# A change to a kernel

A Trainium2 kernel in raw Bass. Each change is traced through the code before it is run; then its result is given, and at the end why.

## The inputs

From the reference program:

~~~python
kernel_name = 'mk_dlrm_tower_d1_rec_r8_8e6c21'
~~~

The reference program's inputs, by name, type and shape:

~~~text
r_dense_features: float32 [2048, 128]
ids: int32 [2048, 26]
tbl_0: float32 [12500, 128]
tbl_1: float32 [1250, 128]
tbl_2: float32 [12500, 128]
tbl_3: float32 [125000, 128]
tbl_4: float32 [12500, 128]
tbl_5: float32 [12500, 128]
tbl_6: float32 [1000, 128]
tbl_7: float32 [1250, 128]
tbl_8: float32 [1250, 128]
tbl_9: float32 [1000, 128]
tbl_10: float32 [1250, 128]
tbl_11: float32 [12500, 128]
tbl_12: float32 [1250, 128]
tbl_13: float32 [12500, 128]
tbl_14: float32 [12500, 128]
tbl_15: float32 [1000, 128]
tbl_16: float32 [1000, 128]
tbl_17: float32 [1000, 128]
tbl_18: float32 [1000, 128]
tbl_19: float32 [12500, 128]
tbl_20: float32 [1000, 128]
tbl_21: float32 [1250, 128]
tbl_22: float32 [1000, 128]
tbl_23: float32 [1250, 128]
tbl_24: float32 [1250, 128]
tbl_25: float32 [1000, 128]
W_top1: float32 [607, 512]
b_top1: float32 [512]
W_top2: float32 [512, 256]
b_top2: float32 [256]
W_top3: float32 [256, 1]
~~~

## The kernel

This version passes the check below. Parts that the changes do not touch are left out, as marked.

~~~python
from collections import namedtuple
from contextlib import ExitStack
import concourse.bass as bass
from concourse import mybir
F32 = mybir.dt.float32
F32R = mybir.dt.float32r
I32 = mybir.dt.int32
ALU = mybir.AluOpType
ACT = mybir.ActivationFunctionType
P = 128
LOOKED_UP = (6, 9, 15, 16, 17, 18, 20, 22, 25)
GATHERED = tuple(f for f in range(26) if f not in LOOKED_UP)
FEATURES = 1 + len(GATHERED) + len(LOOKED_UP)
ROWS = 1 + len(GATHERED)
LOOKUPS = len(LOOKED_UP)
PAIRS = FEATURES * (FEATURES - 1) // 2
# ... lines 17 to 23 stand in the diff
TALL = GROUP * FEATURES
QUAD = 32
ACROSS = (GROUP - 1) * QUAD + QUAD - 4
TURN = BANK // P
TURNS = -(-ROWS // TURN)
UNIT = 8
UNITS = GROUPS // UNIT
COLS_TURNS = -(-LATER // TURN)
K_PAIRS = 3
PK = PAIRS // K_PAIRS
K1 = 1 + K_PAIRS
K_ROWS = 8
HOTS = LOOKUPS * K_ROWS
H1_SLOTS = 2
HOT_SLOTS = 4
ID_SLOTS = 2
ID_BANKS = 1
FIRST_TILES = (0, 1, TILES)
RING_ROWS = 44
# ... lines 43 to 93 stand in the diff
    first_pair, dense_again = D, D + PAIRS
    COLS_STEPS = (-(-COLS_TURNS // 2), COLS_TURNS // 2)
    with ExitStack() as ctx:
        def sb(name, shape, dt=F32):
            return ctx.enter_context(nc.sbuf_tensor(name, shape, dt))
        def sem(name):
            return ctx.enter_context(nc.semaphore(name))
        ident = sb("ident", [P, P])
# ... lines 102 to 105 left out
        w3_sb = sb("w3_sb", [P, N2])
        b1_sb = sb("b1_sb", [P, N1])
        b2_sb = sb("b2_sb", [P, N2])
# ... lines 109 to 112 left out
        index = sb("index", [P, tiles, 26], I32)
        rows = sb("rows", [P, RING_ROWS, D])
        turned = sb("turned", [P, 2, GROUPS, TALL])
        table_ids = sb("table_ids", [P, ID_SLOTS, CHUNK], I32)
        one_hot = sb("one_hot", [RK, HOT_SLOTS, CHUNK], F32R)
# ... lines 118 to 140 stand in the diff
        row_number = ctx.enter_context(nc.psum_tensor("row_number", [P, BANK], F32))
        late_bank = [ctx.enter_context(nc.psum_tensor(f"late_bank{i}", [P, BANK], F32)) for i in range(2)]
        ident_made = sem("ident_made")
        numbers_made = sem("numbers_made")
# ... lines 145 to 157 left out
        id_rows_loaded = sem("id_rows_loaded")
# ... lines 159 to 166 left out
        found_copied = sem("found_copied")
        first_placed = sem("first_placed")
        found_placed = sem("found_placed")
# ... lines 170 to 172 left out
        gram_copied = [sem(f"gram_copied{i}") for i in range(2)]
        cols_turned = sem("cols_turned")
        cols_copied = [sem(f"cols_copied{i}") for i in range(2)]
        pairs_turned = sem("pairs_turned")
        pairs_hi_made = sem("pairs_hi_made")
        pairs_split = sem("pairs_split")
        dense_hi_made = sem("dense_hi_made")
        dense_split = sem("dense_split")
        h1_summed = sem("h1_summed")
        h1_made = sem("h1_made")
        h1_hi_made = sem("h1_hi_made")
        h1_split = sem("h1_split")
        h1_used = sem("h1_used")
        h2_summed = sem("h2_summed")
        h2_made = sem("h2_made")
        y_summed = sem("y_summed")
        y_copied = sem("y_copied")
        y_turned = sem("y_turned")
        y_rows_copied = sem("y_rows_copied")
        stored = sem("stored")
        w1_rows = w1[first_pair:first_pair + PAIRS, :].rearrange("(k p) n -> p k n", p=PK)
        weight_loads = [
# ... lines 195 to 199 left out
            (b1_sb[:], b1),
            (b2_sb[:], b2),
        ]
        index_tiles = ids.rearrange("(n p) f -> p n f", p=P)
# ... lines 204 to 232 stand in the diff
            for g in turns:
                n = t * TURNS + g
                engine.wait_ge(dense_split, TILES + chunk.first + t - 1)
                engine.wait_ge(rows_turned, chunk.first * TURNS + n + 1)
                f0, f1 = turn_range(g)
                to = turned[:, t % 2].rearrange("p i (q f) -> p f q i", q=GROUP)
# ... lines 239 to 245 stand in the diff
            to = turned[:, t % 2].rearrange("p i (q f) -> p f q i", q=GROUP)[:, ROWS:FEATURES]
            of = looked_up[:, :, t * P:(t + 1) * P].rearrange("p s (q i) -> p s q i", q=GROUP)
            copy(to, of).then_inc(placed, 1)
        def wait_all_rows(engine, turns):
            for i in range(2):
# ... lines 251 to 259 stand in the diff
            elif chunk.n == 0:
                bank = late_bank[s % 2]
            else:
                bank = (spare_bank, *late_bank)[s % 3]
# ... lines 264 to 266 left out
        def height(k):
            return P if k == 0 else PK
        block = ctx.enter_context(nc.Block())
        @block.sync
        def _(sp):
            def load_dense(n):
                if n >= tiles:
                    return
                if n * ROWS >= RING_ROWS:
                    sp.wait_ge(rows_turned, turns_until(n * ROWS - RING_ROWS))
                sp.dma_start(rows[:, n * ROWS % RING_ROWS, :], dense_tiles[n]).then_inc(dense_loaded[n % RING_TILES], DMA)
            def load_ids(chunk, s):
                lookup = chunk.n * LOOKUPS + s
                sp.wait_ge(one_hot_made, max(lookup - ID_SLOTS + 1, LOOKUPS) * K_ROWS)
                sp.dma_start(table_ids[:, lookup % ID_SLOTS, 0:width(chunk)],
                             ids_t[LOOKED_UP[s], chunk.first * P:(chunk.first + chunk.tiles) * P].partition_broadcast(P)
                             ).then_inc(ids_loaded[s], DMA)
            def load_table(s):
                of = tables[LOOKED_UP[s]].rearrange("(p k) d -> p (k d)", k=K_ROWS)
                sp.dma_start(raw[s][0:SPREAD], of[0:SPREAD]).then_inc(table_loaded[s], DMA)
# ... lines 287 to 302 stand in the diff
            for s in range(1, LOOKUPS):
                load_table(s)
                if s == 4:
                    load_dense(1)
# ... lines 307 to 310 left out
            for chunk in CHUNKS[:-1]:
                following, ahead = CHUNKS[chunk.n + 1], chunk.first + RING_TILES
                load_ids(following, 0)
# ... lines 314 to 338 stand in the diff
            pool.iota(row_number_int[:], pattern=[[1, K_ROWS]], base=0, channel_multiplier=K_ROWS).then_inc(numbers_made, 1)
            pool.wait_ge(ident_made, 1)
            pool.affine_select(out=ident[:], in_=ident[:], compare_op=ALU.not_equal, fill=1.0, base=0,
# ... lines 342 to 354 left out
        def _(pe):
            def look_up(chunk, blocks):
                for n in blocks:
                    s, k = divmod(n, K_ROWS)
                    if k == 0 and s >= LATE:
                        wait_all_rows(pe, chunk.first * TURNS)
                    if k == 0 and found_before(chunk, s) >= 0:
                        pe.wait_ge(found_copied, (chunk.n + 1) * LOOKUPS + found_before(chunk, s) + 1)
                    if k == 0 and s == 1:
                        pe.wait_ge(y_copied, max(chunk.n, 1))
                    pe.wait_ge(one_hot_made, chunk.n * HOTS + n + 1)
                    hot = one_hot[:, n % HOT_SLOTS, 0:width(chunk)]
                    bank = found_bank(chunk, s)
                    pe.matmul(bank, table_hi[:, s, k, :], hot, start=k == 0, stop=False)
                    pe.matmul(bank, table_lo[:, s, k, :], hot, start=False, stop=k == K_ROWS - 1).then_inc(one_hot_used, 1)
# ... lines 370 to 384 left out
            def products(chunk, t, u):
# ... lines 386 to 392 left out
                pe.wait_ge(gram_copied[n % 2], UNITS + (chunk.first * UNITS + n) // 2)
                for k in range(UNIT):
                    for q in range(GROUP):
                        sample = turned[:, t % 2, u * UNIT + k, q * FEATURES:(q + 1) * FEATURES]
# ... lines 397 to 514 stand in the diff
                    pe.wait_ge(id_values_made, 1)
                if s >= ID_BANKS:
                    pe.wait_ge(ids_copied, s - ID_BANKS + 1)
# ... lines 518 to 528 left out
            pe.wait_ge(ids_copied, LOOKUPS)
            turn_rows(CHUNKS[0], 0, range(TURNS))
            pe.wait_ge(weights_loaded, len(weight_loads) * DMA)
            pe.wait_ge(w1_lo_made, K1)
# ... lines 533 to 539 stand in the diff
                for n in blocks:
                    s = n // K_ROWS
                    if n == K_ROWS - 1 and chunk.n > 0:
                        act.wait_ge(first_placed, chunk.n)
                        act.wait_ge(found_placed, chunk.first - chunk.n)
                    if n % K_ROWS == K_ROWS - 1:
# ... lines 546 to 618 stand in the diff
            act.sem_inc(y_copied, 1)
            def round_table(s):
                act.wait_ge(table_loaded[s], DMA)
                act.wait_ge(table_rest_loaded[s], DMA)
# ... lines 623 to 648 left out
            act.wait_ge(lo_made, LOOKUPS)
            copy_rows(act, CHUNKS[0], 0, (0, 2, 4))
            act.wait_ge(w2_lo_made, 1)
# ... lines 652 to 658 stand in the diff
                wide = width(chunk)
                for n in blocks:
                    s, k = divmod(n, K_ROWS)
# ... lines 662 to 670 left out
                    else:
                        last = nc.vector.tensor_tensor(hot, table_ids[0:RK, (chunk.n * LOOKUPS + s) % ID_SLOTS, 0:wide],
                                                       row_number[0:RK, k:k + 1].broadcast_to([RK, wide]), ALU.is_equal)
                    last.then_inc(one_hot_made, 1)
            def copy(to, of):
                return nc.vector.tensor_tensor(to, of, of, ALU.max)
            def split_dense(chunk, t):
                samples = slice(t * P, (t + 1) * P)
                dense_t = turned[:, t % 2].rearrange("p i (q f) -> p f q i", q=GROUP)[:, 0]
                hi, lo = (part[:, 0, samples].rearrange("p (q i) -> p q i", q=GROUP) for part in (input_hi, input_lo))
# ... lines 681 to 723 stand in the diff
            dve.wait_ge(id_rows_loaded, DMA)
            nc.vector.tensor_copy(id_values, id_rows).then_inc(id_values_made, 1)
            dve.wait_ge(numbers_made, 1)
            nc.vector.tensor_copy(row_number[0:RK, 0:K_ROWS], row_number_int[:]).then_inc(numbers_ready, 1)
# ... lines 728 to 744 left out
            for k in range(K1):
                dve.wait_ge(w1_hi_made, k + 1)
                nc.vector.tensor_tensor(w1_lo[0:height(k), k], w1_raw[0:height(k), k],
                                        w1_hi[0:height(k), k].bitcast(F32), ALU.subtract).then_inc(w1_lo_made, 1)
            dve.wait_ge(w1_lo_made, K1)
            dve.wait_ge(lo_made, LOOKUPS)
            place_found(dve, CHUNKS[0], 0)
# ... lines 752 to 758 stand in the diff
def _rows_by_slot(d):
    at = {}
    for a in range(FEATURES):
# ... lines 762 to 788 left out
~~~

## The check

Each version is built for the chip and then run in the instruction-level simulator with its race detector on. The run must end, and the outputs must be finite and agree with the reference within bounds. A version can fail by a data race, a semaphore race, a deadlock, NaN or inf, wrong values, a read of memory that it has not written, or a refusal by the build. The simulator fills memory that was never written with NaN and refuses most reads of bytes that still belong to an earlier tile. The race detector takes semaphore waits and drains, with what follows from them, as order. Queue order serves between TensorE's matmuls and transposes, except in the row-tile case below; on another engine it does not order a compute instruction's write after an earlier compute instruction's read, whatever the distance. It also counts as data races, when nothing orders them, two engines on one PSUM bank and 32-partition quadrant, reads included; two matmuls from different row tiles of one tiling mode into one bank and quadrant; and two Pool instructions in which different Q7 cores both read or both write the same 16 partitions, the cores being counted from each operand's start partition. A wait on an engine's compute instruction covers its earlier compute instructions. Most reads of SBUF or PSUM bytes last written under another tensor's name are refused, padding included.

## Change 1, to the kernel above

~~~diff
--- before.py
+++ after.py
@@ -17,7 +17,8 @@
 LATER = FEATURES - 1
 BANK = 512
 TILES = 4
-SIZES = (4, 4, 4, 4)
+CHUNK_COUNT = 4
+HALF = TILES // 2
 CHUNK = TILES * P
 GROUP = 4
 GROUPS = P // GROUP
@@ -43,51 +44,47 @@
 RING_TILES = 3
 LATE = 6
 LATE_BLOCKS = {("columns", 6): 4, ("pairs", 2): 4, **{("layer1", n): 4 for n in range(4)}}
-BLOCKS = {
-    2: {("unit", 0, 1): 6, ("unit", 0, 2): 6, ("unit", 0, 3): 6, ("unit", 1, 0): 7, ("unit", 1, 1): 7,
-        ("unit", 1, 2): 8, ("unit", 1, 3): 8, **LATE_BLOCKS},
-    4: {("unit", 0, 1): 2, ("unit", 0, 2): 3, ("unit", 0, 3): 3, **{("unit", 1, u): 4 for u in range(UNITS)},
-        **{("unit", t, u): 3 for t in (2, 3) for u in range(UNITS)}, **LATE_BLOCKS},
-}
-assert all(sum(blocks.values()) == HOTS and sum(n for step, n in blocks.items() if step[0] == "unit") == LATE * K_ROWS
-           for blocks in BLOCKS.values())
+BLOCKS = {("unit", 0, 1): 2, ("unit", 0, 2): 3, ("unit", 0, 3): 3, **{("unit", 1, u): 4 for u in range(UNITS)},
+          **{("unit", t, u): 3 for t in (2, 3) for u in range(UNITS)}, **LATE_BLOCKS}
+assert sum(BLOCKS.values()) == HOTS and sum(n for step, n in BLOCKS.items() if step[0] == "unit") == LATE * K_ROWS
+STEPS = ([("unit", t, u) for t in range(TILES) for u in range(UNITS)] + [("columns", g) for g in range(COLS_TURNS)]
+         + [("pairs", k) for k in range(K_PAIRS)] + [("layer1", n) for n in range(4)])
 LAYER2_AFTER = ((), (0,), (), (1, 2))
 DMA = 16
 SPREAD = 112
-Chunk = namedtuple("Chunk", "n first tiles")
-CHUNKS = [Chunk(n, sum(SIZES[:n]), tiles) for n, tiles in enumerate(SIZES)]
-def width(chunk):
-    return chunk.tiles * P
-def groups_in(chunk):
-    return chunk.tiles * GROUPS
-def steps_of(tiles):
-    return ([("unit", t, u) for t in range(tiles) for u in range(UNITS)] + [("columns", g) for g in range(COLS_TURNS)]
-            + [("pairs", k) for k in range(K_PAIRS)] + [("layer1", n) for n in range(4)])
+Part = namedtuple("Part", "n first tiles at")
+CHUNKS = [Part(n, n * TILES, TILES, 0) for n in range(CHUNK_COUNT)]
+LAST = CHUNKS[-1]
+EARLY = Part(LAST.n, LAST.first, HALF, 0)
+FINAL = Part(LAST.n + 1, LAST.first + HALF, HALF, HALF)
+PARTS = len(CHUNKS) + 1
+def width(part):
+    return part.tiles * P
+def groups_in(part):
+    return part.tiles * GROUPS
+def samples_of(part):
+    return slice(part.at * P, (part.at + part.tiles) * P)
 def offset(row):
     return row * FEATURES - row * (row + 1) // 2
 def turn_range(g):
     return g * TURN, min((g + 1) * TURN, ROWS)
-def turns_before(u, awaited):
-    if awaited and u >= UNITS - 1:
-        return range(TURNS - 1, TURNS - 1 + (u == UNITS))
+def turns_before(u):
     return range(-(-u * TURNS // UNITS), min(-(-(u + 1) * TURNS // UNITS), TURNS))
 def turns_until(row):
     return row // ROWS * TURNS + row % ROWS // TURN + 1
-def blocks_before(chunk, step):
-    steps = steps_of(chunk.tiles)
-    return sum(BLOCKS[chunk.tiles].get(before, 0) for before in steps[:steps.index(step)])
-def blocks_after(chunk, *step):
-    first = blocks_before(chunk, step)
-    return range(first, first + BLOCKS[chunk.tiles].get(step, 0))
-def hots_after(chunk, *step):
-    blocks = blocks_after(chunk, *step)
+def blocks_before(step):
+    return sum(BLOCKS.get(before, 0) for before in STEPS[:STEPS.index(step)])
+def blocks_after(*step):
+    return range(blocks_before(step), blocks_before(step) + BLOCKS.get(step, 0))
+def hots_after(*step):
+    blocks = blocks_after(*step)
     first = 0 if step == ("unit", 0, 0) else min(blocks.start + HOT_SLOTS, HOTS)
     return range(first, min(blocks.stop + HOT_SLOTS, HOTS))
 def dlrm_tower(nc, dense, ids, ids_t, tables, w1, b1, w2, b2, w3, out):
     B, D = dense.shape
     H1, H2 = w1.shape[1], w2.shape[1]
     N1, N2 = H1 // P, H2 // P
-    tiles = sum(SIZES)
+    tiles = CHUNK_COUNT * TILES
     RK = tables[LOOKED_UP[0]].shape[0] // K_ROWS
     assert D == P and PK * K_PAIRS == PAIRS and B == tiles * P
     assert all(tables[f].shape[0] == RK * K_ROWS for f in LOOKED_UP) and K_ROWS % HOT_SLOTS == 0
@@ -118,23 +115,26 @@
         looked_up = sb("looked_up", [P, LOOKUPS, CHUNK])
         input_hi = sb("input_hi", [P, K1, CHUNK], F32R)
         input_lo = sb("input_lo", [P, K1, CHUNK], F32R)
-        y = sb("y", [P, CHUNKS[-1].first])
+        y = sb("y", [P, LAST.first])
         gram = sb("gram", [P, TILES * GROUPS, LATER])
         h1_hi = sb("h1_hi", [P, H1_SLOTS, CHUNK], F32R)
         h1_lo = sb("h1_lo", [P, H1_SLOTS, CHUNK], F32R)
-        pairs = turned[:, (TILES - 1) % 2].rearrange("p i f -> p (i f)")[:, 0:GROUP * PAIRS].rearrange("p (q f) -> p q f", q=GROUP)
+        pairs_room = turned[:, (TILES - 1) % 2].rearrange("p i f -> p (i f)")[:, 0:GROUP * PAIRS]
         raw = [room[0:RK, n * K_ROWS * D:(n + 1) * K_ROWS * D]
                for room in (looked_up[:, 0:LOOKUPS - 2].rearrange("p s b -> p (s b)"), turned[:].rearrange("p a i f -> p (a i f)"))
                for n in range(room.shape[1] // (K_ROWS * D))][0:LOOKUPS]
         late_room = gram[:].rearrange("p a f -> p (a f)")
         h2 = late_room[:, 0:N2 * CHUNK].rearrange("p (n b) -> p n b", n=N2)
-        last_y = late_room[0:1, N2 * CHUNK:(N2 + 1) * CHUNK]
+        half_room = HALF * GROUPS * LATER
+        early_pairs_room = late_room[:, half_room:half_room + GROUP * PAIRS]
+        half_h2 = late_room[:, half_room:half_room + N2 * HALF * P].rearrange("p (n b) -> p n b", n=N2)
+        last_y = late_room[0:1, half_room + N2 * HALF * P:half_room + N2 * HALF * P + CHUNK]
         w1_raw = late_room[:, 0:K1 * H1].rearrange("p (k n) -> p k n", k=K1)
         w2_raw = late_room[:, K1 * H1:K1 * H1 + N1 * H2]
         w1_again = looked_up[:, LOOKUPS - 3, :]
-        y_rows = table_ids[0:CHUNKS[-1].first, 0, 0:P].bitcast(F32)
-        id_rows = table_ids[0:26, 0, 0:SIZES[0] * P]
-        id_values = table_ids[0:26, 1, 0:SIZES[0] * P].bitcast(F32)
+        y_rows = table_ids[0:LAST.first, 0, 0:P].bitcast(F32)
+        id_rows = table_ids[0:26, 0, 0:CHUNK]
+        id_values = table_ids[0:26, 1, 0:CHUNK].bitcast(F32)
         turn_bank = [ctx.enter_context(nc.psum_tensor(f"turn_bank{i}", [P, TURN, P], F32)) for i in range(2)]
         gram_bank = [ctx.enter_context(nc.psum_tensor(f"gram_bank{i}", [P, BANK], F32)) for i in range(2)]
         spare_bank = ctx.enter_context(nc.psum_tensor("spare_bank", [P, BANK], F32))
@@ -204,29 +204,43 @@
         dense_tiles = dense.rearrange("(n p) d -> n p d", p=P)
         free_bank = [bank[:] for bank in (*gram_bank, spare_bank)]
         whole_turn_bank = [turn_bank[i][:].rearrange("p f b -> p (f b)") for i in range(2)]
-        cols_bank = [*whole_turn_bank, *free_bank, whole_turn_bank[0], free_bank[0]]
-        pairs_bank = free_bank
+        whole_cols_bank = [*whole_turn_bank, *free_bank, whole_turn_bank[0], free_bank[0]]
+        half_cols_bank = [spare_bank[:], row_number[:], late_bank[1][:], *free_bank[0:2], spare_bank[:], row_number[:]]
+        whole_pairs_bank = free_bank
+        half_pairs_bank = [spare_bank[:, 0:HALF * P], spare_bank[:, HALF * P:], row_number[:, 0:HALF * P]]
         h1_bank = [late_bank[n % 2][:] for n in range(N1)]
-        h2_bank = [free_bank[2], free_bank[0]]
+        whole_h2_bank = [free_bank[2], free_bank[0]]
+        half_h2_bank = [spare_bank[:], row_number[:]]
         y_bank = late_bank[0][:, 0:TILES]
-        y_rows_bank = late_bank[1][0:CHUNKS[-1].first, 0:P]
+        y_rows_bank = late_bank[1][0:LAST.first, 0:P]
         last_y_bank = late_bank[0][0:1, :]
-        assert len(cols_bank) == COLS_TURNS and len(h2_bank) == N2 and len(LAYER2_AFTER) == N1
+        assert len(whole_cols_bank) == len(half_cols_bank) == COLS_TURNS and len(half_h2_bank) == N2 and len(LAYER2_AFTER) == N1
+        def pairs_of(part):
+            room = early_pairs_room if part is EARLY else pairs_room
+            return room[0:groups_in(part)].rearrange("p (q f) -> p q f", q=GROUP)
+        def cols_bank(part, g):
+            return (whole_cols_bank if part.tiles == TILES else half_cols_bank)[g][0:groups_in(part)]
+        def pairs_bank(part, k):
+            return (whole_pairs_bank if part.tiles == TILES else half_pairs_bank)[k][0:PK]
+        def h2_bank(part, n):
+            return (whole_h2_bank if part.tiles == TILES else half_h2_bank)[n][:, 0:width(part)]
+        def h2_of(part, n):
+            return h2[:, n] if part.tiles == TILES else half_h2[:, n]
         def copy_products(engine, chunk, n):
             mine = int(engine is nc.scalar)
             copy = nc.scalar.copy if mine else nc.vector.tensor_copy
             engine.wait_ge(gram_done, chunk.first * UNITS + n + 1)
             of = gram_bank[mine][0:ACROSS, 0:UNIT * LATER].rearrange("p (k f) -> p k f", k=UNIT)
-            copy(gram[0:ACROSS, n * UNIT:(n + 1) * UNIT, :], of).then_inc(gram_copied[mine], 1)
-        def copy_cols(engine, chunk, g):
+            room = n % (HALF * UNITS) if chunk is LAST else n
+            copy(gram[0:ACROSS, room * UNIT:(room + 1) * UNIT, :], of).then_inc(gram_copied[mine], 1)
+        def copy_cols(engine, part, g):
             copy = nc.scalar.copy if g % 2 else nc.vector.tensor_copy
-            high = groups_in(chunk)
             if g < 2:
-                engine.wait_ge(dense_split, TILES + chunk.first + chunk.tiles)
-            engine.wait_ge(cols_turned, chunk.n * COLS_TURNS + g + 1)
+                engine.wait_ge(dense_split, TILES + part.first + part.tiles)
+            engine.wait_ge(cols_turned, part.n * COLS_TURNS + g + 1)
             for i in range(g * TURN, min((g + 1) * TURN, LATER)):
-                of = cols_bank[g][0:high, i % TURN * P:(i % TURN + 1) * P].rearrange("p (q f) -> p q f", q=GROUP)
-                last = copy(pairs[0:high, :, offset(i):offset(i + 1)], of[:, :, i + 1:FEATURES])
+                of = cols_bank(part, g)[:, i % TURN * P:(i % TURN + 1) * P].rearrange("p (q f) -> p q f", q=GROUP)
+                last = copy(pairs_of(part)[:, :, offset(i):offset(i + 1)], of[:, :, i + 1:FEATURES])
             last.then_inc(cols_copied[g % 2], 1)
         def copy_rows(engine, chunk, t, turns):
             copy = nc.scalar.copy if engine is nc.scalar else nc.vector.tensor_copy
@@ -239,7 +253,8 @@
                 of = turn_bank[n % 2][:, 0:f1 - f0, :].rearrange("p f (q i) -> p f q i", q=GROUP)
                 copy(to[:, f0:f1], of).then_inc(rows_copied[n % 2], 1)
         def place_found(engine, chunk, t):
-            copy, placed = (nc.scalar.copy, found_placed) if engine is nc.scalar else (nc.vector.tensor_copy, first_placed)
+            copy = nc.scalar.copy if engine is nc.scalar else nc.vector.tensor_copy
+            placed = first_placed if t == 0 else found_placed
             engine.wait_ge(found_copied, (chunk.n + 2) * LOOKUPS)
             if t >= 2:
                 engine.wait_ge(gram_done, (chunk.first + t - 1) * UNITS)
@@ -251,9 +266,9 @@
                 if (turns + 1 - i) // 2 > 0:
                     engine.wait_ge(rows_copied[i], (turns + 1 - i) // 2)
         def id_bank(s):
-            return spare_bank[0:RK, 0:width(CHUNKS[0])]
+            return spare_bank[0:RK, 0:CHUNK]
         def id_slot(s):
-            return looked_up[0:RK, LOOKUPS - 2 + (s + 1) % 2, 0:width(CHUNKS[0])]
+            return looked_up[0:RK, LOOKUPS - 2 + (s + 1) % 2, 0:CHUNK]
         def found_bank(chunk, s):
             if s >= LATE:
                 bank = whole_turn_bank[(s + 1) % 2]
@@ -287,16 +302,16 @@
                 sp.dma_start(raw[s][SPREAD:RK], of[SPREAD:RK]).then_inc(table_rest_loaded[s], DMA)
             def store_rows():
                 sp.wait_ge(y_rows_copied, 1)
-                sp.dma_start(out[0:CHUNKS[-1].first * P, :].rearrange("(n p) o -> n (p o)", p=P), y_rows).then_inc(stored, DMA)
-            def store_last(chunk):
-                sp.wait_ge(y_copied, chunk.n + 2)
-                sp.dma_start(out[chunk.first * P:(chunk.first + chunk.tiles) * P, :].rearrange("b n -> n b"),
-                             last_y[:, 0:width(chunk)]).then_inc(stored, DMA)
+                sp.dma_start(out[0:LAST.first * P, :].rearrange("(n p) o -> n (p o)", p=P), y_rows).then_inc(stored, DMA)
+            def store_half(part):
+                sp.wait_ge(y_copied, part.n + 2)
+                sp.dma_start(out[part.first * P:(part.first + part.tiles) * P, :].rearrange("b n -> n b"),
+                             last_y[:, samples_of(part)]).then_inc(stored, DMA)
             def load_index(i):
                 first, end = [*FIRST_TILES, tiles][i:i + 2]
                 sp.dma_start(index[:, first:end, :], index_tiles[:, first:end, :]).then_inc(index_loaded[i], DMA)
             load_index(0)
-            sp.dma_start(id_rows, ids_t[:, 0:width(CHUNKS[0])]).then_inc(id_rows_loaded, DMA)
+            sp.dma_start(id_rows, ids_t[:, 0:CHUNK]).then_inc(id_rows_loaded, DMA)
             load_table(0)
             load_dense(0)
             load_index(1)
@@ -314,25 +329,20 @@
                 load_ids(following, 1)
                 load_dense(ahead)
                 load_ids(following, 2)
-                if chunk.tiles == 2:
-                    load_ids(following, 3)
-                    load_dense(ahead + 1)
-                    load_ids(following, 4)
-                    load_ids(following, 5)
-                else:
-                    load_dense(ahead + 1)
-                    load_ids(following, 3)
-                    load_ids(following, 4)
-                    load_dense(ahead + 2)
-                    load_ids(following, 5)
-                    load_dense(ahead + 3)
+                load_dense(ahead + 1)
+                load_ids(following, 3)
+                load_ids(following, 4)
+                load_dense(ahead + 2)
+                load_ids(following, 5)
+                load_dense(ahead + 3)
                 for s in range(LATE, LOOKUPS):
                     load_ids(following, s)
-            for n in range(CHUNKS[-1].first + RING_TILES, tiles):
+            for n in range(LAST.first + RING_TILES, tiles):
                 load_dense(n)
             store_rows()
-            store_last(CHUNKS[-1])
-            sp.wait_ge(stored, 2 * DMA)
+            store_half(EARLY)
+            store_half(FINAL)
+            sp.wait_ge(stored, 3 * DMA)
         @block.gpsimd
         def _(pool):
             pool.memset(ident[:], 0.0).then_inc(ident_made, 1)
@@ -397,118 +407,154 @@
                         last = pe.matmul(gram_bank[n % 2][q * QUAD:q * QUAD + FEATURES, k * LATER:(k + 1) * LATER],
                                          sample, sample[:, 0:LATER], start=True, stop=True)
                 last.then_inc(gram_done, 1)
-            def turn_products(chunk, g, more):
-                high = groups_in(chunk)
+            def turn_products(part, g):
                 if g == 0:
                     for i in range(2):
-                        pe.wait_ge(gram_copied[i], UNITS + (chunk.first + chunk.tiles) * UNITS // 2)
-                if more and cols_bank[g] is free_bank[2]:
-                    pe.wait_ge(found_copied, (chunk.n + 2) * LOOKUPS + LATE - 2)
-                if g >= COLS_TURNS - 2:
-                    pe.wait_ge(cols_copied[0], chunk.n * COLS_STEPS[0] + g - (COLS_TURNS - 2) + 1)
+                        pe.wait_ge(gram_copied[i], UNITS + (part.first + part.tiles) * UNITS // 2)
+                if part.tiles == TILES:
+                    if g == 2 and part is not LAST:
+                        pe.wait_ge(found_copied, (part.n + 2) * LOOKUPS + LATE - 2)
+                    if g >= COLS_TURNS - 2:
+                        pe.wait_ge(cols_copied[0], part.n * COLS_STEPS[0] + g - (COLS_TURNS - 2) + 1)
+                else:
+                    if g == 0:
+                        pe.wait_ge(y_rows_copied, 1)
+                    if g >= COLS_TURNS - 2:
+                        pe.wait_ge(cols_copied[g - (COLS_TURNS - 2)], part.n * COLS_STEPS[g - (COLS_TURNS - 2)] + 1)
                 for i in range(g * TURN, min((g + 1) * TURN, LATER)):
-                    last = pe.transpose(cols_bank[g][0:high, i % TURN * P:i % TURN * P + ACROSS], gram[0:ACROSS, 0:high, i],
-                                        ident[0:ACROSS, 0:ACROSS])
+                    last = pe.transpose(cols_bank(part, g)[:, i % TURN * P:i % TURN * P + ACROSS],
+                                        gram[0:ACROSS, 0:groups_in(part), i], ident[0:ACROSS, 0:ACROSS])
                 last.then_inc(cols_turned, 1)
-            def turn_pairs(chunk, k):
-                high = groups_in(chunk)
+            def turn_pairs(part, k):
+                high = groups_in(part)
                 if k == 0:
                     for i in range(2):
-                        pe.wait_ge(cols_copied[i], (chunk.n + 1) * COLS_STEPS[i])
-                to = pairs_bank[k][0:PK, 0:width(chunk)].rearrange("p (t q i) -> p q t i", q=GROUP, i=GROUPS)
+                        pe.wait_ge(cols_copied[i], (part.n + 1) * COLS_STEPS[i])
+                to = pairs_bank(part, k).rearrange("p (t q i) -> p q t i", q=GROUP, i=GROUPS)
                 for q in range(GROUP):
-                    last = pe.transpose(to[:, q], pairs[0:high, q, k * PK:(k + 1) * PK], ident[0:high, 0:high])
+                    last = pe.transpose(to[:, q], pairs_of(part)[:, q, k * PK:(k + 1) * PK], ident[0:high, 0:high])
                 last.then_inc(pairs_turned, 1)
-            def add_layer1(chunk, n, k):
-                p, cols, wide = height(k), slice(n * P, (n + 1) * P), width(chunk)
+            def add_layer1(part, n, k):
+                p, cols = height(k), slice(n * P, (n + 1) * P)
                 for w, x in ((w1_hi, input_hi), (w1_hi, input_lo), (w1_lo, input_hi)):
-                    last = pe.matmul(h1_bank[n][:, 0:wide], w[0:p, k, cols], x[0:p, k, 0:wide],
+                    last = pe.matmul(h1_bank[n][:, 0:width(part)], w[0:p, k, cols], x[0:p, k, samples_of(part)],
                                      start=k == 0 and x is input_hi and w is w1_hi, stop=k == K1 - 1 and w is w1_lo)
                 return last
-            def dense_ahead(chunk, n, more):
+            def dense_ahead(part, n):
                 if n == 0:
-                    pe.wait_ge(dense_split, TILES + chunk.first + chunk.tiles)
-                    pe.wait_ge(y_copied, chunk.n + 1)
-                if more:
-                    pe.wait_ge(found_copied, (chunk.n + 2) * LOOKUPS + LATE - 1 + n)
-                add_layer1(chunk, n, 0)
-            def layer1(chunk, n):
+                    pe.wait_ge(dense_split, TILES + part.first + part.tiles)
+                    pe.wait_ge(y_copied, part.n + 1)
+                if part.tiles == TILES:
+                    pe.wait_ge(found_copied, (part.n + 2) * LOOKUPS + LATE - 1 + n)
+                elif n == 1:
+                    pe.wait_ge(cols_copied[0], part.n * COLS_STEPS[0] + 2)
+                add_layer1(part, n, 0)
+            def layer1(part, n):
                 if n >= 2:
-                    pe.wait_ge(h1_split, chunk.n * N1 + n - 1)
+                    pe.wait_ge(h1_split, part.n * N1 + n - 1)
                 for k in range(int(n < 2), K1):
                     if n == 0:
-                        pe.wait_ge(pairs_split, chunk.n * K_PAIRS + k)
-                    last = add_layer1(chunk, n, k)
+                        pe.wait_ge(pairs_split, part.n * K_PAIRS + k)
+                    last = add_layer1(part, n, k)
                 last.then_inc(h1_summed, 1)
-            def layer2(chunk, k):
-                wide = width(chunk)
-                pe.wait_ge(h1_split, chunk.n * N1 + k + 1)
+            def layer2(part, k):
+                wide = width(part)
+                pe.wait_ge(h1_split, part.n * N1 + k + 1)
                 for n in range(N2):
                     for w, x in ((w2_hi, h1_hi), (w2_hi, h1_lo), (w2_lo, h1_hi)):
-                        last = pe.matmul(h2_bank[n][:, 0:wide], w[:, k, n * P:(n + 1) * P], x[:, k % H1_SLOTS, 0:wide],
+                        last = pe.matmul(h2_bank(part, n), w[:, k, n * P:(n + 1) * P], x[:, k % H1_SLOTS, 0:wide],
                                          start=k == 0 and x is h1_hi and w is w2_hi, stop=k == N1 - 1 and w is w2_lo)
                     if k == N1 - 1:
                         last.then_inc(h2_summed, 1)
                     elif n == N2 - 1:
                         last.then_inc(h1_used, 1)
-            def layer3(chunk):
-                pe.wait_ge(h2_made, (chunk.n + 2) * N2)
-                for t in range(chunk.tiles):
+            def layer3(part):
+                pe.wait_ge(h2_made, (part.n + 2) * N2)
+                for t in range(part.tiles):
                     for k in range(N2):
-                        last = pe.matmul(y_bank[:, t:t + 1], h2[:, k, t * P:(t + 1) * P], w3_sb[:, k:k + 1],
+                        last = pe.matmul(y_bank[:, t:t + 1], h2_of(part, k)[:, t * P:(t + 1) * P], w3_sb[:, k:k + 1],
                                          start=k == 0, stop=k == N2 - 1)
                 last.then_inc(y_summed, 1)
-            def last_layer3(chunk):
-                wide = width(chunk)
+            def half_layer3(part):
                 for k in range(N2):
-                    pe.wait_ge(h2_made, (chunk.n + 1) * N2 + k + 1)
-                    last = pe.matmul(last_y_bank[:, 0:wide], w3_sb[:, k:k + 1], h2[:, k, 0:wide], start=k == 0, stop=k == N2 - 1)
+                    pe.wait_ge(h2_made, (part.n + 1) * N2 + k + 1)
+                    last = pe.matmul(last_y_bank[:, 0:width(part)], w3_sb[:, k:k + 1], h2_of(part, k), start=k == 0, stop=k == N2 - 1)
                 last.then_inc(y_summed, 1)
-            def turn_outputs(chunk):
-                pe.wait_ge(y_copied, chunk.n + 1)
+            def turn_outputs():
+                pe.wait_ge(y_copied, LAST.n + 1)
                 pe.transpose(y_rows_bank, y[:], ident[:]).then_inc(y_turned, 1)
             def work_off(chunk, following):
-                more = following is not None
-                for t in range(chunk.tiles):
-                    awaited = not more and t == chunk.tiles - 2
+                for t in range(TILES):
                     for u in range(UNITS):
-                        if t + 1 < chunk.tiles:
-                            turn_rows(chunk, t + 1, turns_before(u, awaited))
+                        if t + 1 < TILES:
+                            turn_rows(chunk, t + 1, turns_before(u))
                         products(chunk, t, u)
-                        if more:
-                            look_up(following, blocks_after(chunk, "unit", t, u))
-                        elif t == 0 and u == UNITS - 1:
-                            turn_outputs(chunk)
-                    if awaited:
-                        turn_rows(chunk, t + 1, turns_before(UNITS, awaited))
-                dense_ahead(chunk, 0, more)
+                        look_up(following, blocks_after("unit", t, u))
+                dense_ahead(chunk, 0)
                 for g in range(COLS_TURNS):
-                    turn_products(chunk, g, more)
-                    if more:
-                        if g == COLS_TURNS - 1:
-                            pe.wait_ge(cols_copied[1], chunk.n * COLS_STEPS[1] + 1)
-                        look_up(following, blocks_after(chunk, "columns", g))
+                    turn_products(chunk, g)
+                    if g == COLS_TURNS - 1:
+                        pe.wait_ge(cols_copied[1], chunk.n * COLS_STEPS[1] + 1)
+                    look_up(following, blocks_after("columns", g))
                 for k in range(K_PAIRS):
                     turn_pairs(chunk, k)
-                    if more:
-                        look_up(following, blocks_after(chunk, "pairs", k))
-                if not more:
-                    pe.wait_ge(y_rows_copied, 1)
-                dense_ahead(chunk, 1, more)
+                    look_up(following, blocks_after("pairs", k))
+                dense_ahead(chunk, 1)
                 for n in range(N1):
                     layer1(chunk, n)
-                    if more:
-                        look_up(following, blocks_after(chunk, "layer1", n))
+                    look_up(following, blocks_after("layer1", n))
                     for k in LAYER2_AFTER[n]:
                         layer2(chunk, k)
-                if more:
-                    turn_rows(following, 0, range(0, 2))
+                turn_rows(following, 0, range(0, 2))
                 layer2(chunk, N1 - 1)
-                if more:
-                    turn_rows(following, 0, range(2, TURNS))
-                    layer3(chunk)
-                else:
-                    last_layer3(chunk)
+                turn_rows(following, 0, range(2, TURNS))
+                layer3(chunk)
+            def work_off_last():
+                for t in range(HALF):
+                    for u in range(UNITS):
+                        turn_rows(LAST, t + 1, turns_before(u))
+                        products(LAST, t, u)
+                    if t == 0:
+                        turn_outputs()
+                turn_rows(LAST, 3, (0,))
+                dense_ahead(EARLY, 0)
+                for g in range(COLS_TURNS):
+                    turn_products(EARLY, g)
+                pe.wait_ge(cols_copied[1], EARLY.n * COLS_STEPS[1] + 2)
+                products(LAST, 2, 0)
+                for k in range(K_PAIRS):
+                    turn_pairs(EARLY, k)
+                turn_rows(LAST, 3, (1,))
+                products(LAST, 2, 1)
+                dense_ahead(EARLY, 1)
+                layer1(EARLY, 0)
+                turn_rows(LAST, 3, (2,))
+                layer1(EARLY, 1)
+                products(LAST, 2, 2)
+                layer2(EARLY, 0)
+                layer1(EARLY, 2)
+                turn_rows(LAST, 3, (3,))
+                products(LAST, 2, 3)
+                layer2(EARLY, 1)
+                layer1(EARLY, 3)
+                layer2(EARLY, 2)
+                layer2(EARLY, 3)
+                turn_rows(LAST, 3, (4,))
+                half_layer3(EARLY)
+                for u in range(UNITS):
+                    products(LAST, 3, u)
+                dense_ahead(FINAL, 0)
+                for g in range(COLS_TURNS):
+                    turn_products(FINAL, g)
+                for k in range(K_PAIRS):
+                    turn_pairs(FINAL, k)
+                dense_ahead(FINAL, 1)
+                for n in range(N1):
+                    layer1(FINAL, n)
+                    for k in LAYER2_AFTER[n]:
+                        layer2(FINAL, k)
+                layer2(FINAL, N1 - 1)
+                half_layer3(FINAL)
             def spread_ids(s):
                 if s == 0:
                     pe.wait_ge(ident_made, 2)
@@ -533,7 +579,7 @@
             pe.wait_ge(w2_lo_made, 1)
             for chunk in CHUNKS[:-1]:
                 work_off(chunk, CHUNKS[chunk.n + 1])
-            work_off(CHUNKS[-1], None)
+            work_off_last()
         @block.scalar
         def _(act):
             def copy_found(chunk, blocks):
@@ -546,73 +592,95 @@
                         act.wait_ge(one_hot_used, (chunk.n + 1) * HOTS + n + 1)
                         bank = found_bank(chunk, s)
                         nc.scalar.copy(looked_up[:, s, 0:width(chunk)], bank).then_inc(found_copied, 1)
-            def copy_pairs(chunk, k):
-                wide = width(chunk)
-                act.wait_ge(pairs_turned, chunk.n * K_PAIRS + k + 1)
-                nc.scalar.copy(input_hi[0:PK, 1 + k, 0:wide], pairs_bank[k][0:PK, 0:wide]).then_inc(pairs_hi_made, 1)
-            def relu1(chunk, n):
-                wide = width(chunk)
+            def copy_pairs(part, k):
+                act.wait_ge(pairs_turned, part.n * K_PAIRS + k + 1)
+                nc.scalar.copy(input_hi[0:PK, 1 + k, samples_of(part)], pairs_bank(part, k)).then_inc(pairs_hi_made, 1)
+            def relu1(part, n):
+                wide = width(part)
                 if n >= H1_SLOTS:
-                    act.wait_ge(h1_used, chunk.n * (N1 - 1) + n - H1_SLOTS + 1)
-                act.wait_ge(h1_summed, chunk.n * N1 + n + 1)
+                    act.wait_ge(h1_used, part.n * (N1 - 1) + n - H1_SLOTS + 1)
+                act.wait_ge(h1_summed, part.n * N1 + n + 1)
                 for to, made in ((h1_hi[:, n % H1_SLOTS, 0:wide], h1_hi_made), (h1_bank[n][:, 0:wide], h1_made)):
                     nc.scalar.activation(to, h1_bank[n][:, 0:wide], ACT.Relu, bias=b1_sb[:, n:n + 1]).then_inc(made, 1)
-            def relu2(chunk, n):
-                wide = width(chunk)
-                act.wait_ge(h2_summed, chunk.n * N2 + n + 1)
-                nc.scalar.activation(h2[:, n, 0:wide], h2_bank[n][:, 0:wide], ACT.Relu,
-                                     bias=b2_sb[:, n:n + 1]).then_inc(h2_made, 1)
+            def relu2(part, n):
+                act.wait_ge(h2_summed, part.n * N2 + n + 1)
+                nc.scalar.activation(h2_of(part, n), h2_bank(part, n), ACT.Relu, bias=b2_sb[:, n:n + 1]).then_inc(h2_made, 1)
             def copy_output_rows():
                 act.wait_ge(one_hot_made, len(CHUNKS) * HOTS)
                 act.wait_ge(y_turned, 1)
                 nc.scalar.copy(y_rows, y_rows_bank).then_inc(y_rows_copied, 1)
-            def copy_output(chunk, last):
-                act.wait_ge(y_summed, chunk.n + 1)
-                if last:
-                    nc.scalar.copy(last_y[:, 0:width(chunk)], last_y_bank[:, 0:width(chunk)]).then_inc(y_copied, 1)
+            def copy_output(part):
+                act.wait_ge(y_summed, part.n + 1)
+                if part.tiles < TILES:
+                    nc.scalar.copy(last_y[:, samples_of(part)], last_y_bank[:, 0:width(part)]).then_inc(y_copied, 1)
                 else:
-                    nc.scalar.copy(y[:, chunk.first:chunk.first + chunk.tiles], y_bank[:, 0:chunk.tiles]).then_inc(y_copied, 1)
+                    nc.scalar.copy(y[:, part.first:part.first + part.tiles], y_bank[:, 0:part.tiles]).then_inc(y_copied, 1)
             def work_off(chunk, following):
-                more = following is not None
-                for t in range(chunk.tiles):
-                    awaited = not more and t == chunk.tiles - 2
+                for t in range(TILES):
                     for u in range(UNITS):
-                        if u == 0 and t == chunk.tiles - 2:
-                            place_found(act, chunk, chunk.tiles - 1)
-                            if more:
-                                copy_found(following, range(blocks_before(chunk, ("unit", t, 0))))
-                        if t + 1 < chunk.tiles:
-                            copy_rows(act, chunk, t + 1, turns_before(u, awaited))
+                        if u == 0 and t == TILES - 2:
+                            place_found(act, chunk, TILES - 1)
+                            copy_found(following, range(blocks_before(("unit", t, 0))))
+                        if t + 1 < TILES:
+                            copy_rows(act, chunk, t + 1, turns_before(u))
                         if u % 2:
                             copy_products(act, chunk, t * UNITS + u)
-                        if u == 1 and t < chunk.tiles - 2:
+                        if u == 1 and t < TILES - 2:
                             place_found(act, chunk, t + 1)
-                        if more and t >= chunk.tiles - 2:
-                            copy_found(following, blocks_after(chunk, "unit", t, u))
-                        if not more and t == 0 and u == UNITS - 1:
-                            copy_output_rows()
-                    if awaited:
-                        copy_rows(act, chunk, t + 1, turns_before(UNITS, awaited))
+                        if t >= TILES - 2:
+                            copy_found(following, blocks_after("unit", t, u))
                 for g in range(COLS_TURNS):
                     if g % 2:
                         copy_cols(act, chunk, g)
-                    if more:
-                        copy_found(following, blocks_after(chunk, "columns", g))
+                    copy_found(following, blocks_after("columns", g))
                 for k in range(K_PAIRS):
                     copy_pairs(chunk, k)
-                    if more:
-                        copy_found(following, blocks_after(chunk, "pairs", k))
+                    copy_found(following, blocks_after("pairs", k))
                 for n in range(N1):
                     relu1(chunk, n)
-                    if more:
-                        copy_found(following, blocks_after(chunk, "layer1", n))
-                if more:
-                    copy_rows(act, following, 0, (0,))
+                    copy_found(following, blocks_after("layer1", n))
+                copy_rows(act, following, 0, (0,))
                 for n in range(N2):
                     relu2(chunk, n)
-                if more:
-                    copy_rows(act, following, 0, (2, 4))
-                copy_output(chunk, not more)
+                copy_rows(act, following, 0, (2, 4))
+                copy_output(chunk)
+            def work_off_last():
+                for t in range(HALF):
+                    for u in range(UNITS):
+                        copy_rows(act, LAST, t + 1, [g for g in turns_before(u) if g % 2 == 0])
+                        if u % 2:
+                            copy_products(act, LAST, t * UNITS + u)
+                        if u == 1 and t == 0:
+                            place_found(act, LAST, 1)
+                    if t == 0:
+                        copy_output_rows()
+                copy_rows(act, LAST, 3, (0,))
+                for g in range(1, COLS_TURNS, 2):
+                    copy_cols(act, EARLY, g)
+                for k in range(K_PAIRS):
+                    copy_pairs(EARLY, k)
+                copy_products(act, LAST, 2 * UNITS + 1)
+                relu1(EARLY, 0)
+                copy_rows(act, LAST, 3, (2,))
+                relu1(EARLY, 1)
+                relu1(EARLY, 2)
+                copy_products(act, LAST, 2 * UNITS + 3)
+                relu1(EARLY, 3)
+                for n in range(N2):
+                    relu2(EARLY, n)
+                copy_rows(act, LAST, 3, (4,))
+                copy_output(EARLY)
+                for u in range(1, UNITS, 2):
+                    copy_products(act, LAST, 3 * UNITS + u)
+                for g in range(1, COLS_TURNS, 2):
+                    copy_cols(act, FINAL, g)
+                for k in range(K_PAIRS):
+                    copy_pairs(FINAL, k)
+                for n in range(N1):
+                    relu1(FINAL, n)
+                for n in range(N2):
+                    relu2(FINAL, n)
+                copy_output(FINAL)
             act.sem_inc(found_copied, LOOKUPS)
             act.sem_inc(gram_copied[1], UNITS)
             act.sem_inc(h2_made, N2)
@@ -652,7 +720,7 @@
             act.wait_ge(w1_lo_made, K1)
             for chunk in CHUNKS[:-1]:
                 work_off(chunk, CHUNKS[chunk.n + 1])
-            work_off(CHUNKS[-1], None)
+            work_off_last()
         @block.vector
         def _(dve):
             def one_hots(chunk, blocks):
@@ -681,43 +749,69 @@
                 copy(hi, dense_t).then_inc(dense_hi_made, 1)
                 dve.wait_ge(dense_hi_made, chunk.first + t + 1)
                 nc.vector.tensor_tensor(lo, dense_t, hi.bitcast(F32), ALU.subtract).then_inc(dense_split, 1)
-            def split_pairs(chunk, k):
-                wide = width(chunk)
-                dve.wait_ge(pairs_hi_made, chunk.n * K_PAIRS + k + 1)
-                nc.vector.tensor_tensor(input_lo[0:PK, 1 + k, 0:wide], pairs_bank[k][0:PK, 0:wide],
-                                        input_hi[0:PK, 1 + k, 0:wide].bitcast(F32), ALU.subtract).then_inc(pairs_split, 1)
-            def split_h1(chunk, n):
-                wide = width(chunk)
-                dve.wait_ge(h1_hi_made, chunk.n * N1 + n + 1)
-                dve.wait_ge(h1_made, chunk.n * N1 + n + 1)
+            def split_pairs(part, k):
+                of, samples = pairs_bank(part, k), samples_of(part)
+                dve.wait_ge(pairs_hi_made, part.n * K_PAIRS + k + 1)
+                nc.vector.tensor_tensor(input_lo[0:PK, 1 + k, samples], of, input_hi[0:PK, 1 + k, samples].bitcast(F32),
+                                        ALU.subtract).then_inc(pairs_split, 1)
+            def split_h1(part, n):
+                wide = width(part)
+                dve.wait_ge(h1_hi_made, part.n * N1 + n + 1)
+                dve.wait_ge(h1_made, part.n * N1 + n + 1)
                 nc.vector.tensor_tensor(h1_lo[:, n % H1_SLOTS, 0:wide], h1_bank[n][:, 0:wide],
                                         h1_hi[:, n % H1_SLOTS, 0:wide].bitcast(F32), ALU.subtract).then_inc(h1_split, 1)
             def work_off(chunk, following):
-                more = following is not None
-                for t in range(chunk.tiles):
+                for t in range(TILES):
                     for u in range(UNITS):
                         if u % 2 == 0:
                             copy_products(dve, chunk, t * UNITS + u)
                         if u + 1 == UNITS:
                             split_dense(chunk, t)
-                        if more:
-                            one_hots(following, hots_after(chunk, "unit", t, u))
+                        one_hots(following, hots_after("unit", t, u))
                 for g in range(COLS_TURNS):
                     if g % 2 == 0:
                         copy_cols(dve, chunk, g)
-                    if more:
-                        one_hots(following, hots_after(chunk, "columns", g))
+                    one_hots(following, hots_after("columns", g))
                 for k in range(K_PAIRS):
                     split_pairs(chunk, k)
-                    if more:
-                        one_hots(following, hots_after(chunk, "pairs", k))
+                    one_hots(following, hots_after("pairs", k))
                 for n in range(N1):
-                    if more:
-                        one_hots(following, hots_after(chunk, "layer1", n))
+                    one_hots(following, hots_after("layer1", n))
                     split_h1(chunk, n)
-                if more:
-                    place_found(dve, following, 0)
-                    copy_rows(dve, following, 0, (1, 3))
+                place_found(dve, following, 0)
+                copy_rows(dve, following, 0, (1, 3))
+            def work_off_last():
+                for t in range(HALF):
+                    for u in range(UNITS):
+                        copy_rows(dve, LAST, t + 1, [g for g in turns_before(u) if g % 2])
+                        if u % 2 == 0:
+                            copy_products(dve, LAST, t * UNITS + u)
+                        if u == 1 and t == 1:
+                            place_found(dve, LAST, 2)
+                    split_dense(LAST, t)
+                for g in range(0, COLS_TURNS, 2):
+                    copy_cols(dve, EARLY, g)
+                copy_products(dve, LAST, 2 * UNITS)
+                for k in range(K_PAIRS):
+                    split_pairs(EARLY, k)
+                copy_rows(dve, LAST, 3, (1,))
+                place_found(dve, LAST, 3)
+                split_h1(EARLY, 0)
+                split_h1(EARLY, 1)
+                copy_products(dve, LAST, 2 * UNITS + 2)
+                split_h1(EARLY, 2)
+                copy_rows(dve, LAST, 3, (3,))
+                split_dense(LAST, 2)
+                split_h1(EARLY, 3)
+                copy_products(dve, LAST, 3 * UNITS)
+                split_dense(LAST, 3)
+                copy_products(dve, LAST, 3 * UNITS + 2)
+                for g in range(0, COLS_TURNS, 2):
+                    copy_cols(dve, FINAL, g)
+                for k in range(K_PAIRS):
+                    split_pairs(FINAL, k)
+                for n in range(N1):
+                    split_h1(FINAL, n)
             dve.sem_inc(gram_copied[0], UNITS)
             dve.sem_inc(one_hot_used, HOTS)
             dve.sem_inc(dense_split, TILES)
@@ -752,7 +846,7 @@
             copy_rows(dve, CHUNKS[0], 0, (1, 3))
             for chunk in CHUNKS[:-1]:
                 work_off(chunk, CHUNKS[chunk.n + 1])
-            work_off(CHUNKS[-1], None)
+            work_off_last()
 _TABLES = [f"tbl_{i}" for i in range(26)]
 _INS = ["r_dense_features", "ids", *_TABLES, "W_top1", "b_top1", "W_top2", "b_top2", "W_top3"]
 _BY_PARTITION = ("b_top1", "b_top2", "W_top3")
~~~

### Trace

1. Hunks in order.
 - Constants: SIZES becomes CHUNK_COUNT, HALF and Part. Parts EARLY (n=3, first 12, 2 tiles, at 0) and FINAL (n=4, first 14, 2 tiles, at 2) split the last chunk; BLOCKS keeps only the 4-tile table.
 - SBUF views: early_pairs_room, half_h2 and a moved last_y, all inside gram.
 - Banks: half_cols_bank, half_pairs_bank, half_h2_bank on spare_bank, row_number, late_bank1 and the gram banks.
 - copy_products folds the last chunk with n % 8; place_found picks its semaphore by t; copy_cols takes a part.
 - SP: store_half twice, stored up to 3*16.
 - PE, ACT, DVE: work_off loses its tail case, work_off_last is new.

2. Sizes. FEATURES 27, LATER 26, ROWS 18, TURNS 5, UNITS 4, COLS_TURNS 7, COLS_STEPS (4,3), PAIRS 351, PK 117. gram holds 128*26 = 3328 words per partition. half_room = 64*26 = 1664; early pairs take 1664..3068, half_h2 (N2=2) 1664..2176, last_y 2176..2688. All lie inside gram.

3. Does the fold overwrite products that are still needed? Unit 8 goes to room 0. copy_products waits gram_done 48+8+1 = 57, which `products(LAST, 2, 0)` raises, and PE issues that after all seven turn_products(EARLY). A wait on a PE instruction covers its earlier ones, so the reads are finished.

4. Is found_placed now met by different increments? ACT places t=1, DVE t=2 and t=3. DVE's t=2 comes after `copy_products(dve, LAST, 4)`, which needs products(LAST,1,0). The wait inside products is left out; since tile 1 must be placed before that product, ACT's increment would precede. DVE's two are in order on one queue. No fault is visible in the printed lines.

5. Row copies split by engine. t=1: turns 0,2,4 on ACT, 1,3 on DVE; n = 5+g, so rows_copied[1] counts ACT's and rows_copied[0] DVE's. t=2 has n = 10+g and the parities swap. Every copy waits `rows_turned`; PE's bank reuse waits are in the left-out turn_rows. For t=3 the dense_split wait is 4+12+2 = 18, reached after split_dense(LAST,1), so the dense row of slot 1 has been read. DVE's split_dense of tiles 2 and 3 follows the copies of units 10 and 12, so its rows are complete.

6. Cols banks of EARLY: spare, row_number, late1, gram0, gram1, spare, row_number. Can PE write row_number while DVE still compares against it? g=0 waits `y_rows_copied, 1`; ACT raised that after `one_hot_made, len(CHUNKS) * HOTS` = 288. That orders DVE's reads, and late1's y_rows read as well. The gram banks are covered by gram_copied ≥ 4+28 = 32. g=5 waits cols_copied[0] ≥ 13 (g=0 copied from spare), g=6 waits cols_copied[1] ≥ 10 (g=1 copied from row_number). products(LAST,2,0) reuses gram0 after cols_copied[1] ≥ 11, which is g=3.

7. Pairs banks of EARLY. `half_pairs_bank = [spare_bank[:, 0:HALF * P], spare_bank[:, HALF * P:], row_number[:, 0:HALF * P]]`. spare_bank is [P, 512] F32, 2 KiB per partition: exactly one PSUM bank. So k=0 and k=1 are columns 0..255 and 256..511 of one bank, partitions 0..116 both, hence the same four quadrants. In the whole-chunk form the three entries are gram0, gram1 and spare, three separate banks.

8. What orders k=1 against k=0? PE, turn_pairs(EARLY,0): waits cols_copied[0] ≥ 16 and [1] ≥ 12, four transposes, pairs_turned becomes 10. turn_pairs(EARLY,1): the only waits stand under `if k == 0`, so PE goes straight on to write spare columns 256..511. ACT, copy_pairs(EARLY,0): waits pairs_turned ≥ 3*3+0+1 = 10, then reads spare columns 0..255. Nothing holds PE's k=1 transposes until that read ends, nor the read until they end. PE write and ACT read meet on one bank and the same quadrants, without order.

9. A second meeting follows. DVE, split_pairs(EARLY,0): waits pairs_hi_made ≥ 10, then reads spare columns 0..255. ACT, copy_pairs(EARLY,1): waits only pairs_turned ≥ 11 and reads spare columns 256..511. Neither waits for the other; pairs_split is awaited by PE alone, in layer1. DVE's read of k=0 is likewise unordered with PE's k=1 writes.

10. Do disjoint columns excuse it? The Trainium skill's PSUM page says a collision goes by bank × quadrant, whether or not the bytes coincide, and that a ScalarE read beside a VectorE read collides too; its rule is to guard by bank and quadrant. The check counts reads included. Queue order cannot serve, because these are three engines.

11. Remaining places. h2 of EARLY goes to spare and row_number after layer1 has waited pairs_split ≥ 12, so all split reads are done. dense_ahead(EARLY,1) writes late1 after cols_copied[0] ≥ 14 (g=2 copied). half_h2 overwrites early_pairs_room only after h2_summed, which is behind turn_pairs on PE. FINAL's pairs lie in turned slot 1 after tile 3's products. y_copied: 1+3 = 4 for EARLY's start, 5 for FINAL's, 6 for the last store; stored reaches 3*16. No deadlock shows: PE's products(LAST,2,0) needs only tile-2 copies made earlier, and ACT and DVE wait in PE's order.

12. FINAL uses the same half_pairs_bank, so the conflict comes a second time with pairs_turned 13 and 14.

13. Weighing. No earlier printed line breaks, and no operand looks illegal. The stored values would probably be right if the accesses were ordered, but turn_pairs(EARLY,1) on PE against copy_pairs(EARLY,0) on ACT in spare_bank has no semaphore between them on any schedule, and ACT against DVE reads repeat it. The forecast is a data race, a PSUM bank conflict in spare_bank while the early half's pairs are turned.

Verdict before the run: it fails with a data race (chance of passing: 4 in 100).

### Result

The version failed with a data race.

~~~text
PsumBankConflict: PSUM bank conflict (core 0): Activation READ(spare_bank) and the earlier PE WRITE(spare_bank) both use PSUM bank 4, partitions 0-31, and nothing orders them: the earlier instruction is PE instruction #3075 and engine Activation is only synchronized with PE instructions through #3071.
Prior Instruction I-4883 :  PE Matmult out=[dt.float32@spare_bank_set+352:[[512, 117], [128, 2], [1, 32]]] in=[dt.float32@ident_set:[[128, 64], [1, 64]], dt.float32@gram_set+2834:[[3328, 64], [1, 117]]] start_tensor_calc=True stop_tensor_calc=True is_transpose=True tile_size=(64, 128) tile_position=(0, 0)  update:S[pairs_turned]++1
Current Instruction I-5951 : ACT TensorCopy wait:S[pairs_turned]>=10 out=[dt.float32r@input_hi_set+512:[[2048, 117], [1, 256]]] in=[dt.float32@spare_bank_set:[[512, 117], [1, 256]]]  update:S[pairs_hi_made]++1
~~~

## Trying a fix

Steps 7 and 8 found it. PE's offset 352 is q=3 of `turn_pairs(EARLY, 1)`; ACT's wait for 10 belongs to k=0 and reaches only #3071. Give k=1 `late_bank[1]`, free until `dense_ahead(EARLY, 1)`, which must then await `pairs_split`. FINAL shares both lines.

~~~diff
--- before.py
+++ after.py
@@ -208,5 +208,5 @@
         half_cols_bank = [spare_bank[:], row_number[:], late_bank[1][:], *free_bank[0:2], spare_bank[:], row_number[:]]
         whole_pairs_bank = free_bank
-        half_pairs_bank = [spare_bank[:, 0:HALF * P], spare_bank[:, HALF * P:], row_number[:, 0:HALF * P]]
+        half_pairs_bank = [spare_bank[:, 0:HALF * P], late_bank[1][:, 0:HALF * P], row_number[:, 0:HALF * P]]
         h1_bank = [late_bank[n % 2][:] for n in range(N1)]
         whole_h2_bank = [free_bank[2], free_bank[0]]
@@ -448,5 +448,5 @@
                     pe.wait_ge(found_copied, (part.n + 2) * LOOKUPS + LATE - 1 + n)
                 elif n == 1:
-                    pe.wait_ge(cols_copied[0], part.n * COLS_STEPS[0] + 2)
+                    pe.wait_ge(pairs_split, part.n * K_PAIRS + 2)
                 add_layer1(part, n, 0)
             def layer1(part, n):
~~~

The three pair turns now use three banks, so PE, ACT and DVE meet on none. The new waits are 11 for EARLY and 14 for FINAL; both follow ACT's read through `pairs_hi_made`, and the column copies were already awaited by `turn_pairs`. DVE needs only earlier PE work to reach those counts, so no deadlock is expected. The remaining risk is a hidden fault in left-out waits of `turn_rows` or `products`. Chance of passing: 83 in 100.

The patched version passed the check.

The pass confirms that separate banks and the later wait leave no conflict that the simulator reports; neither line was tested alone, and the patched version was not run on a chip. It cures the fault. `dense_ahead` of a half, at n=1, can no longer overlap the copy and split of k=1. A `pairs_split` wait before k=1 in `turn_pairs` was another place. "DVE needs only earlier PE work" is false: `split_pairs` also waits `pairs_hi_made`, raised by ACT.

## Why change 1 failed

The deciding rule is in the PSUM page of the Trainium skill and in the check: accesses of different engines conflict by bank and 32-partition quadrant, disjoint columns included. In the kernel before the change, `pairs_bank = free_bank` gave three separate banks, so `turn_pairs` needed no wait after k=0.

A chip would be exposed too: the PSUM page measures such overlaps as error 1004 with wrong read data. The failed version was not run on a chip.

The trace in hindsight. The forecast was right. Steps 7 and 8 decided it, and the message names their pair.

Step 9's second meeting, `split_pairs(EARLY, 0)` against `copy_pairs(EARLY, 1)` or PE's k=1 writes, is likely but not named; the patched version lacks it, since each k has its own bank. The same holds for step 12's repeat in FINAL.

Steps 4 and 5 leaned on left-out waits inside `products` and `turn_rows`. The pass of the patched version, which leaves those places alone, found no fault in them in the simulator.

Step 11 says that `products(LAST, 2, 0)` "needs only tile-2 copies". That is false: it also stands behind the printed waits on `gram_copied` and `cols_copied[1]`. Of PE's work, the copies which raise both need only what is issued before it, so no deadlock follows.

To carry over. When halved outputs are packed as column halves of one PSUM bank, check that every two engines that access the bank in a common quadrant are ordered, two readers included, because order is needed per bank and quadrant rather than per column. The engine filling the second half may wait for all readers of the first, or the readers may wait until both halves are filled and then take turns. When the repair moves such an output to another bank, find that bank's next writer and the wait before it.
